# A change to a kernel

A Trainium2 kernel in raw Bass. Each change is traced through the code before it is run; then its result is given, and at the end why.

## The inputs

The reference program's inputs, by name, type and shape:

~~~text
L0_attn_x: float32 [32, 256, 128]
L0_attn_qkv_w: float32 [128, 384]
L0_attn_qkv_b: float32 [384]
L0_attn_rq_w: float32 [128, 32]
L0_attn_rq_b: float32 [32]
L0_attn_rkv_w: float32 [128, 64]
L0_attn_rkv_b: float32 [64]
L0_attn_rout_w: float32 [32, 128]
L0_attn_rout_b: float32 [128]
L0_attn_out_w: float32 [128, 128]
L0_attn_out_b: float32 [128]
L0_attn_gl_w: float32 [8, 1]
L0_attn_gr_w: float32 [8, 1]
L0_ffn_weight: float32 [128, 128]
L0_ffn_ln_gamma: float32 [128]
L0_ffn_ln_beta: float32 [128]
L1_attn_W_qkv: float32 [128, 384]
L1_attn_b_qkv: float32 [384]
L1_attn_W_out: float32 [128, 128]
L1_attn_b_out: float32 [128]
L1_attn_w_sur: float32 [128]
L1_attn_b_sur: float32 []
L1_attn_threshold: float32 []
L1_ffn_w1_w: float32 [512, 128]
L1_ffn_w1_s: float32 [512]
L1_ffn_w2_w: float32 [512, 128]
L1_ffn_w2_s: float32 [512]
L1_ffn_h1_w: float32 [512, 512]
L1_ffn_h1_s: float32 [512]
L1_ffn_h2_w: float32 [512, 512]
L1_ffn_h2_s: float32 [512]
L1_ffn_w3_w: float32 [128, 512]
L1_ffn_w3_s: float32 [128]
~~~

## The kernel

This version passes the check below. Parts that the changes do not touch are left out, as marked.

~~~python
from contextlib import ExitStack
import numpy as np
import concourse.bass as bass
from concourse import mybir
F32 = mybir.dt.float32
BF16 = mybir.dt.bfloat16
I32 = mybir.dt.int32
ALU = mybir.AluOpType
ACT = mybir.ActivationFunctionType
AX_X = mybir.AxisListType.X
P = 128
NB, T, D = 32, 256, 128
BLK = T // P
H, HD = 16, 8
HP = H // 2
NLAT, LH, LD = 64, 4, 32
POOL = T // NLAT
HID = 512
HC = HID // P
# ... lines 20 to 22 left out
MLO = 32
NM = H + LH
# ... lines 25 to 30 left out
SCOLS = H * T + H * P
UNIT = 2 * BANK
UNITS = SCOLS // UNIT
def shape_constants():
# ... lines 35 to 40 left out
    first = own | ((q == 0) & (k == 0))
# ... lines 42 to 64 left out
    rows = np.arange(P)[:, None, None] // NLAT
# ... lines 66 to 78 left out
    def __init__(self, sem, per=1, step=1, start=0):
        self.sem, self.per, self.step, self.start = sem, per, step, start
    def at(self, s, n=None):
        n = self.per if n is None else n
        each = self.per * self.step
        return s.t * each + (n * self.step + self.start - s.lag * each)
# ... lines 85 to 95 left out
class Run:
    def __init__(self, phase, t):
        self.phase, self.t = phase, t
        self.norm, self.first, self.middle, self.last, self.end, self.out = (Sequence(t, LAG[n]) if n in phase.stages else None for n in LAG)
    def before(self):
        if self.phase.trips > 1:
            return Run(self.phase, self.t - 1)
        return next(Run(p, self.t - 1) for p in PHASES if p.t0 <= self.t - 1 < p.t0 + p.trips)
class Buffer:
    def __init__(self, ap, uses, full, free):
        self.ap, self.uses, self.full, self.free = ap, uses, full, free
    def use(self, run, name):
        before = 0
# ... lines 109 to 116 left out
class Use:
    def __init__(self, buffer, count):
        self.ap, self.full, self.free, self.count = buffer.ap, buffer.full, buffer.free, count
    def wait_free(self, pe):
        pe.wait_ge(self.free, self.count + 1)
    def wait_full(self, eng):
# ... lines 123 to 129 stand in the diff
    ctx = ExitStack()
    with ctx:
        def sb(name, shape, dt=F32):
            return ctx.enter_context(nc.sbuf_tensor(name, list(shape), dt))
# ... lines 134 to 136 left out
        def sig(name, per=1, step=1, start=0):
            s = Signal(sem(name), per, step, start)
            if start:
                ahead.append(s)
            return s
        ident, ident_bf = sb("ident", [P, P]), sb("ident_bf", [P, P], BF16)
# ... lines 143 to 161 left out
        s1, s2, g1, g2 = (sb(n, [P, HC]) for n in ("s1", "s2", "g1", "g2"))
# ... lines 163 to 197 left out
        q_st = [sb(f"q_st{n}", [P, HP, 2, T], BF16) for n in range(2)]
        k_st = [sb(f"k_st{n}", [P, HP, T], BF16) for n in range(2)]
        v_st = [sb(f"v_st{n}", [P, BLK, H, 32]) for n in range(2)]
# ... lines 201 to 207 stand in the diff
        rsum, rrec = sb("rsum", [P, BLK * H]), sb("rrec", [P, BLK * H])
        lo_t = sb("lo_t", [2 * LD, T])
# ... lines 210 to 220 left out
        emb = sb("emb", [P, BLK, 2 * D])
# ... lines 222 to 229 left out
        x1res, spike = sb("x1res", [P, BLK, D]), sb("spike", [P, BLK])
        zmin, zsq, zsr, zd = (sb(n, [P, BLK * H]) for n in ("zmin", "zsq", "zsr", "zd"))
        prob1 = prob0[:].rearrange("p (h c) -> p h c", h=H)
        y1 = local
        hid1, hid2, hid3 = (sb(n, [P, HC, T]) for n in ("hid1", "hid2", "hid3"))
# ... lines 235 to 238 left out
        pm = ctx.enter_context(nc.psum_tensor("pm", [P, 2, BANK], F32))
        N, F, M, L, E, O = "norm", "first", "middle", "last", "end", "out"
# ... lines 241 to 251 stand in the diff
        score_banks = buffer("unit0", pu[:, 0, :], UNIT_USES[0]) | buffer("unit1", pu[:, 1, :], UNIT_USES[1]) | buffer("av", pav[:, :], AV_USES)
        misc_banks = buffer("misc0", pm[:, 0, :], MISC_USES[0]) | buffer("misc1", pm[:, 1, :], MISC_USES[1])
        unit = avuse = lambda run, n: score_banks[n].use(run, n)
        misc = lambda run, n: misc_banks[n].use(run, n)
# ... lines 256 to 267 left out
        xq_ready = sig("xq_ready", start=1)
        pooled_ready = sig("pooled_ready")
        hi_ready = [sig("hi_ready0"), sig("hi_ready1")]
        parts_ready = [sig("parts_ready0"), sig("parts_ready1")]
# ... lines 272 to 278 stand in the diff
        var1, rstd1, xn1_ready, x1res_ready = sig("var1"), sig("rstd1"), sig("xn1_ready"), sig("x1res_ready")
        imp_ready, eimp_ready = sig("imp_ready"), sig("eimp_ready")
        xs1_ready = sig("xs1_ready")
        mink_ready, exps_ready, emb_ready = (sig(n) for n in ("mink_ready", "exps_ready", "emb_ready"))
        v1_ready = sig("v1_ready")
        zmin_ready, zsr_ready, zsum_ready, zln_ready = (sig(n) for n in ("zmin_ready", "zsr_ready", "zsum_ready", "zln_ready"))
        sqrt_done, ln_done, exp1_done = sig("sqrt_done", UNITS), sig("ln_done", UNITS), sig("exp1_done")
        SUMMED_BY_POOL, SQUARED_LOG_BY_POOL = (0, 1, 2, 3, 4), (1, 3, 5)
        sum_done = [sig("sum_done_dve", UNITS - len(SUMMED_BY_POOL)), sig("sum_done_pool", len(SUMMED_BY_POOL))]
        hid2_ready, hid3_ready, xatt_ready, vst_ready = sig("hid2_ready"), sig("hid3_ready"), sig("xatt_ready"), sig("vst_ready")
        sq_done = [sig("sq_done_act", UNITS - len(SQUARED_LOG_BY_POOL)), sig("sq_done_pool", len(SQUARED_LOG_BY_POOL))]
# ... lines 290 to 296 stand in the diff
                self.eng, self.counter, self.seq, self.n = eng, counter, seq, 0
            def __call__(self, ins, after=None):
# ... lines 299 to 303 left out
            def end(self):
# ... lines 305 to 348 left out
        def _(sp):
# ... lines 350 to 357 left out
            for dst, src in loads:
                sp.dma_start(dst, src).then_inc(consts_in, 16)
            def stack(layer, s, run):
                sp.wait_ge(stacked[layer].sem, stacked[layer].at(s, 0))
                apart(sp)
                sp.wait_ge(parts_ready[layer].sem, parts_ready[layer].at(s))
                apart(sp)
                for side, cols in enumerate((slice(0, T), slice(T, 2 * T))):
                    for part in range(3):
                        slots = [n for n, pair in enumerate(SLOTS) if pair[side] == part]
                        step = slots[1] - slots[0]
                        sp.dma_start(scr[layer, side, :, slots[0]:slots[-1] + 1:step, :],
                                     bc(parts[:, part:part + 1, cols], [P, len(slots), T])).then_inc(scr_written[layer].sem, 16)
                sp.wait_ge(scr_written[layer].sem, scr_written[layer].at(s))
                apart(sp)
# ... lines 373 to 380 stand in the diff
                    sp.dma_start(q_st[layer][e * half:(e + 1) * half, :, e, :],
                                 scr[layer, 0].rearrange("(p e d) s t -> e (d s) p t", e=2, d=HD)[e]).then_inc(stacked[layer].sem, 16)
                sp.dma_start(k_st[layer][:], scr[layer, 1].rearrange("(p r) s t -> (r s) p t", p=HP)).then_inc(stacked[layer].sem, 16)
# ... lines 384 to 392 stand in the diff
                    sp.dma_start(out_seq[bass.ds(o.index(), 1)].rearrange("o p k d -> p (o k) d"), xold[:]).then_inc(out_done.sem, 16)
                if f:
                    stack(0, f, run)
                if a:
                    if f:
# ... lines 398 to 403 stand in the diff
        @block.vector
        def _(dve):
# ... lines 406 to 493 left out
            def split1(m, link):
                dve.wait_ge(hi_ready[1].sem, hi_ready[1].at(m))
                link(V.tensor_tensor(resid[:], qk_t[:], parts[:, 0, :], ALU.subtract))
                link(V.tensor_copy(parts[:, 1, :], resid[:]))
                V.tensor_tensor(parts[:, 2, :], resid[:], parts[:, 1, :], ALU.subtract).then_inc(parts_ready[1].sem, 1)
            def head_norm(layer, use, dst, link, extra=None):
# ... lines 500 to 519 left out
            def latent_projections(run, f):
                u = misc(run, "rqkv")
                u.wait_full(dve)
                V.tensor_scalar(rq_t[:], u.ap[0:LD, 0:T], b_rq[:], None, ALU.add).then_inc(rq_ready.sem, 1)
                V.tensor_scalar(rk_t[:], u.ap[0:LD, T:T + NLAT], 1.0 / POOL, b_rk[:], ALU.mult, ALU.add)
                last = V.scalar_tensor_tensor(rv[:], u.ap[:, T + NLAT:T + NLAT + LD], 1.0 / POOL, b_rv[:], ALU.mult, ALU.add)
                last.then_inc(u.free, 1)
                u.wait_drained(dve)
                V.tensor_tensor(rk_m[:], bc(rk_t[:].unsqueeze(1), [LD, LH, NLAT]), bc(lat_rows[:].unsqueeze(2), [LD, LH, NLAT]), ALU.mult).then_inc(rk_ready.sem, 1)
                V.tensor_tensor(rv_st[:, :, 0:LD], bc(rv[:].unsqueeze(1), [P, LH // 2, LD]), lat_cols[:], ALU.mult).then_inc(rv_ready.sem, 1)
            def values0(run, f):
                u = misc(run, "v")
                u.wait_full(dve)
                V.tensor_tensor(v_st[0][:, :, :, 0:VC], u.ap[:, 0:BLK * H * VC].rearrange("p (k h c) -> p k h c", k=BLK, c=VC),
                                bc(b_vg0[:].unsqueeze(1), [P, BLK, H, VC]), ALU.add).then_inc(u.free, 1)
            def latent_maxima(run):
                u = misc(run, "lmax")
# ... lines 537 to 547 stand in the diff
                V.tensor_copy(lo_t[:], u.ap[0:2 * LD, 0:T]).then_inc(u.free, 1)
            def latent_norm(run, link):
                u = misc(run, "loT")
                u.wait_full(dve)
                t = u.ap[:, 0:2 * 2 * LD].rearrange("p (k c) -> p k c", k=BLK)
                link(V.tensor_scalar(lsum[:], t[:, :, LD:LD + LH], 0.5, None, ALU.max))
                link(V.reciprocal(lrec[:], lsum[:]))
                V.tensor_tensor(lat[:].rearrange("p k (h d) -> p k h d", h=LH), t[:, :, 0:LD].rearrange("p k (h d) -> p k h d", h=LH),
                                bc(lrec[:].unsqueeze(3), [P, BLK, LH, LD // LH]), ALU.mult).then_inc(u.free, 1)
# ... lines 557 to 561 left out
            def attended(run, m, half):
                u = avuse(run, "av0")
                c = slice(half * BANK, (half + 1) * BANK)
                if half == 0:
                    dve.wait_ge(av0_half.sem, av0_half.at(m))
                else:
                    u.wait_full(dve)
                last = V.tensor_copy(o_t[:].rearrange("p v t -> p (v t)")[:, c], u.ap[:, c])
                if half:
                    last.then_inc(u.free, 1)
# ... lines 572 to 596 left out
            def importance(l, link):
                dve.wait_ge(xs1_ready.sem, xs1_ready.at(l))
                link(V.tensor_reduce(out=imp[:], in_=xs1, axis=AX_X, op=ALU.add))
                V.tensor_scalar(imp[:], imp[:], b_sur[:], None, ALU.add).then_inc(imp_ready.sem, 1)
# ... lines 601 to 623 left out
            def embedding(m, link):
# ... lines 625 to 632 left out
                V.tensor_scalar(e3[:, :, 0:1], ctime[:].unsqueeze(2), 0.5, None, ALU.mult).then_inc(emb_ready.sem, 1)
# ... lines 634 to 638 left out
            def clamp_minima(run):
                unit(run, f"min{UNITS - 1}").wait_drained(dve)
                V.tensor_scalar(zmin[:], zmin[:], MIN_COSH, None, ALU.max).then_inc(zmin_ready.sem, 1)
            def clamp_cosh(run, n):
                u = unit(run, f"min{n}")
                if run.end:
# ... lines 645 to 671 stand in the diff
                u = misc(run, "y1")
                dve.wait_ge(xatt_ready.sem, xatt_ready.at(e))
                u.wait_full(dve)
                V.tensor_tensor(xatt[:], u.ap[:, 0:T].rearrange("p (k d) -> p k d", k=BLK), xatt[:], ALU.add).then_inc(u.free, 1)
            def output(run, o):
# ... lines 677 to 679 left out
                misc(run.before(), "y1").wait_drained(dve)
                apart(dve)
                u.wait_full(dve)
                V.tensor_tensor(xold[:], u.ap[:, 0:T].rearrange("p (k d) -> p k d", k=BLK), xatt[:], ALU.add).then_inc(u.free, 1)
            def iteration(run):
# ... lines 685 to 688 left out
                def minima(*units):
                    for n in units:
                        if l:
                            heads_reduced(unit(run, f"min{n}"), n, zblocks, ALU.min, False)
                            clamp_cosh(run, n)
                def maxima(*units):
                    for n in units:
                        if f:
                            u = unit(run, f"max{n}")
# ... lines 698 to 721 stand in the diff
                    values0(run, f)
                if m:
# ... lines 724 to 766 stand in the diff
        @block.gpsimd
        def _(pool):
            G = nc.gpsimd
            RMAX, RADD = bass.bass_isa.ReduceOp.max, bass.bass_isa.ReduceOp.add
# ... lines 771 to 834 left out
            def importance_products(run, m):
                misc(run, "embT").wait_full(pool)
                G.tensor_tensor(xs1, xn1[:], bc(w_sur[:].unsqueeze(1), [P, BLK, D]), ALU.mult).then_inc(xs1_ready.sem, 1)
            def window(run, n):
# ... lines 839 to 847 left out
                else:
                    t = c.rearrange("p (h q) -> p h q", q=P)
                    G.affine_select(out=t, in_=t, compare_op=ALU.is_gt, fill=0.0, base=0,
                                    pattern=[[0, 8], [1, P]], channel_multiplier=-1).then_inc(masked0.sem, 1)
            def sum_cosh(l, n):
# ... lines 853 to 858 stand in the diff
                G.tensor_tensor(zs[:, c], zs[:, c], zs[:, c], ALU.mult).then_inc(sq_done[1].sem, 1)
            def attended_input(run, e):
                if run.out:
                    misc(run, "yffn").wait_drained(pool)
                    apart(pool)
                G.tensor_copy(xatt[:], x1res[:]).then_inc(xatt_ready.sem, 1)
            def residual1(run, l):
                if run.end:
                    pool.wait_ge(xatt_ready.sem, xatt_ready.at(run.end))
                G.tensor_tensor(x1res[:], x1[:], bc(b_out1[:].unsqueeze(1), [P, BLK, D]), ALU.add).then_inc(x1res_ready.sem, 1)
            def values1(run, l):
                pool.wait_ge(v1_ready.sem, v1_ready.at(l))
                if run.end:
                    avuse(run, "av1").wait_full(pool)
                apart(pool)
                G.tensor_copy(v_st[1][:, :, :, 0:HD], v_mid[:].rearrange("p k (h d) -> p k h d", d=HD)).then_inc(vst_ready.sem, 1)
            def iteration(run):
# ... lines 876 to 879 left out
                if l:
                    if run.end:
                        pool.wait_ge(vst_ready.sem, vst_ready.at(run.end))
                        apart(pool)
                    G.tensor_copy(v_mid[:], v_new[:]).then_inc(v1_ready.sem, 1)
# ... lines 885 to 892 stand in the diff
                    attended_input(run, e)
                if l:
# ... lines 895 to 898 left out
                if f:
                    clip_input(run, f)
                    pool.wait_ge(x_in.sem, x_in.at(f))
                    G.tensor_tensor(xres[:], x[:], bc(b_out0[:].unsqueeze(1), [P, BLK, D]), ALU.add).then_inc(xres_ready.sem, 1)
                squares(5)
                if a:
                    power(rs, ve, var0, rstd0, a)
# ... lines 906 to 915 stand in the diff
        @block.scalar
        def _(act):
            S = nc.scalar
            act.wait_ge(zeros_set, 1)
# ... lines 920 to 926 stand in the diff
            for n in range(2):
                last = S.activation(v_st[n][:].rearrange("p k h c -> p (k h) c")[:, :, HD], bc(minus1[:], [P, BLK * H]), ACT.Copy, scale=-1.0)
# ... lines 929 to 946 left out
            def hi_part(layer, other, s):
                if other:
                    act.wait_ge(scr_written[1 - layer].sem, scr_written[1 - layer].at(other))
                S.activation(parts[:, 0, :], qk_t[:], ACT.Copy).then_inc(hi_ready[layer].sem, 1)
            def operands0(run, f):
                u = misc(run, "qk")
                u.wait_full(act)
                if run.last:
                    act.wait_ge(parts_ready[1].sem, parts_ready[1].at(run.last))
                S.activation(qk_t[:, 0:T], u.ap[:, 0:T], ACT.Identity, bias=b_qk0[:, 0:1])
                S.activation(qk_t[:, T:2 * T], u.ap[:, T:2 * T], ACT.Identity, bias=b_qk0[:, 1:2]).then_inc(u.free, 1)
                u.wait_drained(act)
                hi_part(0, run.last, f)
# ... lines 960 to 965 stand in the diff
                S.activation(prob_l[:].rearrange("p a q -> p (a q)"), u.ap, ACT.Exp, scale=SCALE).then_inc(u.free, 1)
            def weights0(run, n):
                u = unit(run, f"exp{n}")
                u.wait_full(act)
                S.activation(prob0[:, n * UNIT:(n + 1) * UNIT], u.ap, ACT.Exp, scale=SCALE).then_inc(u.free, 1)
            def gate_exp(m):
                act.wait_ge(glog_ready.sem, glog_ready.at(m))
                S.activation(gexp[:], glog[:], ACT.Exp, scale=-1.0).then_inc(gexp_ready.sem, 1)
            def importance_exp(l):
                act.wait_ge(imp_ready.sem, imp_ready.at(l))
                S.activation(eimp[:], imp[:], ACT.Exp, scale=-1.0).then_inc(eimp_ready.sem, 1)
            def norm_exps(m, link):
                act.wait_ge(mink_ready.sem, mink_ready.at(m))
                link(S.activation(lnw[:], mink[:], ACT.Ln))
                S.activation(rnom[:], lnw[:], ACT.Exp, scale=-0.5)
                link(S.activation(nom[:], lnw[:], ACT.Exp, scale=0.5))
                S.activation(epos[:], nom[:], ACT.Exp)
                S.activation(eneg[:], nom[:], ACT.Exp, scale=-1.0).then_inc(exps_ready.sem, 1)
# ... lines 984 to 994 stand in the diff
                for n, c in enumerate(chunks):
                    o = n * BANK
                    last = S.activation(hid1[:, c, :], u.ap[:, o:o + T], ACT.Silu, scale=s1[:, c:c + 1])
                last.then_inc(sil_ready.sem, 1)
            def hidden(u, chunks, dst, g):
                u.wait_full(act)
                for n, c in enumerate(chunks):
                    last = S.activation(dst[:, c, :], u.ap[:, n * T:(n + 1) * T], ACT.Identity, scale=g[:, c:c + 1])
                last.then_inc(u.free, 1)
            def gelu(layer, done):
                flat = layer[:].rearrange("p c t -> p (c t)")
                S.activation(flat, flat, ACT.Gelu).then_inc(done.sem, 1)
# ... lines 1007 to 1009 left out
            def minima_root(l):
                act.wait_ge(zmin_ready.sem, zmin_ready.at(l))
                roots(zsq[:], zsr[:], zmin[:]).then_inc(zsr_ready.sem, 1)
            def root(run, l, n):
                c = slice(n * UNIT, (n + 1) * UNIT)
                unit(run, f"min{n}").wait_drained(act)
                roots(zc[:, c], zs[:, c], zc[:, c]).then_inc(sqrt_done.sem, 1)
# ... lines 1017 to 1028 left out
            def weights1(run, n):
# ... lines 1030 to 1039 left out
                S.activation(dst, u.ap.rearrange("p (h c) -> p h c", c=width), ACT.Exp, scale=-4.0 * SCALE).then_inc(u.free, 1)
# ... lines 1041 to 1043 left out
            def iteration(run):
                a, f, m, l, e, o = run.norm, run.first, run.middle, run.last, run.end, run.out
                link = links_of(act, act_link, run)
                def logs(*units):
                    for n in units:
                        if e:
                            log(e, n)
                            if n not in SQUARED_LOG_BY_POOL:
                                square_log(e, n)
# ... lines 1053 to 1129 stand in the diff
        @block.tensor
        def _(pe):
            PE = nc.tensor
# ... lines 1133 to 1188 left out
            def attend(use, layer, groups=range(4), m=None):
                first = lambda h: prob1[:, h, 0:T] if layer else prob0[:, h * T:(h + 1) * T]
# ... lines 1191 to 1207 left out
            def attended_t(use_t, layer):
                use_t.wait_free(pe)
                for k in range(BLK):
                    for v in range(4):
                        last = PE.transpose(use_t.ap[:, k * BANK + v * P:k * BANK + (v + 1) * P], o_t[:, v, k * P:(k + 1) * P], ident[:])
                last.then_inc(use_t.full, 1)
            def transposed(u, srcs):
                u.wait_free(pe)
# ... lines 1216 to 1226 stand in the diff
                misc(run, "xT").wait_drained(pe)
                u.wait_free(pe)
                PE.matmul(u.ap[:, 0:T], w_qkv0[:, 0:D], xn_t[:], start=True, stop=True)
                PE.matmul(u.ap[:, T:2 * T], w_qkv0[:, D:2 * D], xn_t[:], start=True, stop=True).then_inc(u.full, 1)
            def project_latent(run, f):
# ... lines 1232 to 1236 left out
                PE.matmul(u.ap[:, T + NLAT:T + NLAT + LD], pooled[:].rearrange("p a l -> p (a l)"), w_rkv[:, LD:2 * LD], start=True, stop=True).then_inc(u.full, 1)
# ... lines 1238 to 1243 left out
            def latent_scores(run, m):
                u = misc(run, "lmax")
                u.wait_free(pe)
                pe.wait_ge(rk_ready.sem, rk_ready.at(m))
                for k in range(BLK):
                    PE.matmul(u.ap[:, k * T:(k + 1) * T], rq_t[:, k * P:(k + 1) * P], rk_m[:].rearrange("p h l -> p (h l)"), start=(k == 0), stop=False)
                PE.matmul(u.ap, ident_bf[:], winl[:], start=False, stop=True).then_inc(u.full, 1)
# ... lines 1251 to 1307 left out
            def feed1(u, c, of):
                if c == of[0]:
                    u.wait_free(pe)
                w, o = slice(c * P, (c + 1) * P), (c - of[0]) * BANK
                PE.matmul(u.ap[:, o:o + T], w1t[:, w], xn1_t[:], start=True, stop=True)
                last = PE.matmul(u.ap[:, o + T:o + 2 * T], w2t[:, w], xn1_t[:], start=True, stop=True)
                if c == of[-1]:
                    last.then_inc(u.full, 1)
# ... lines 1316 to 1323 left out
            def feed_out(run, k):
                u = misc(run, "yffn")
                if k == 0:
                    u.wait_free(pe)
                c = slice(k * P, (k + 1) * P)
                for n in range(HC):
                    last = PE.matmul(u.ap[:, c], hid3[:, n, c], w3t[:, n, :], start=(n == 0), stop=(n == HC - 1))
                if k == BLK - 1:
                    last.then_inc(u.full, 1)
            def outputs_t(run):
                avuse(run, "avT1").wait_drained(pe)
                transposed(misc(run, "yT"), [y1[:, 0, :], y1[:, 1, :]])
# ... lines 1336 to 1343 left out
            def iteration(run):
                a, f, m, l, e, o = run.norm, run.first, run.middle, run.last, run.end, run.out
                maxima = lambda *units: [scores_by_query(unit(run, f"max{n}"), 0, n, (win0, win1)) for n in units if f]
                minima = lambda *units: [scores_by_query(unit(run, f"min{n}"), 1, n, (cau0,)) for n in units if l]
                transposes = lambda *units: [squares_by_key(run, unit(run, f"sub{n}"), e, n) for n in units if e]
                weights = lambda *units: [scores_by_key(unit(run, f"exp{n}"), n) for n in units if m]
                feed2 = lambda *chunks: feed(unit(run, "f2"), h1t, hid1, chunks, range(HC)) if l else None
                feed3 = lambda *chunks: feed(unit(run, "f3"), h2t, hid2, chunks, range(HC)) if e else None
                attend0 = lambda *groups: attend(avuse(run, "av0"), 0, groups, m) if m else None
                attend1 = lambda *groups: attend(avuse(run, "av1"), 1, groups) if e else None
                if m:
                    misc(run.before(), "mT").wait_drained(pe)
# ... lines 1356 to 1456 stand in the diff
       "L0_attn_rout_b", "L0_attn_out_w", "L0_attn_out_b", "L0_attn_gl_w", "L0_attn_gr_w", "L0_ffn_weight", "L0_ffn_ln_gamma",
       "L0_ffn_ln_beta", "L1_attn_W_qkv", "L1_attn_b_qkv", "L1_attn_W_out", "L1_attn_b_out", "L1_attn_w_sur", "L1_attn_b_sur",
# ... lines 1459 to 1478 left out
~~~

## The check

Each version is built for the chip and then run in the instruction-level simulator with its race detector on. The run must end, and the outputs must be finite and agree with the reference within bounds. A version can fail by a data race, a semaphore race, a deadlock, NaN or inf, wrong values, a read of memory that it has not written, or a refusal by the build. The simulator fills memory that was never written with NaN and refuses most reads of bytes that still belong to an earlier tile. The race detector takes semaphore waits and drains, with what follows from them, as order. Queue order serves between TensorE's matmuls and transposes, except in the row-tile case below; on another engine it does not order a compute instruction's write after an earlier compute instruction's read, whatever the distance. It also counts as data races, when nothing orders them, two engines on one PSUM bank and 32-partition quadrant, reads included; two matmuls from different row tiles of one tiling mode into one bank and quadrant; and two Pool instructions in which different Q7 cores both read or both write the same 16 partitions, the cores being counted from each operand's start partition. A wait on an engine's compute instruction covers its earlier compute instructions. Most reads of SBUF or PSUM bytes last written under another tensor's name are refused, padding included.

## Change 1, to the kernel above

~~~diff
--- before.py
+++ after.py
@@ -123,7 +123,7 @@
         eng.wait_ge(self.full, self.count + 1)
     def wait_drained(self, eng):
         eng.wait_ge(self.free, self.count + 2)
-DVE_LINKS = {"norm": 2, "first": 2, "middle": 20, "last": 8, "end": 8}
+DVE_LINKS = {"norm": 2, "first": 1, "middle": 27, "last": 1, "end": 6}
 def bc(ap, shape):
     return ap.to_broadcast(list(shape))
 def build(nc, A, out):
@@ -201,7 +201,6 @@
         rq_t, rk_t, rk_m = sb("rq_t", [LD, T]), sb("rk_t", [LD, NLAT]), sb("rk_m", [LD, LH, NLAT])
         rv, rv_st = sb("rv", [P, LD]), sb("rv_st", [P, LH // 2, 2 * LD])
         nmax = [sb("nmax0", [P, BLK, NM]), sb("nmax1", [P, BLK, H])]
-        nmax2 = [sb(f"nmax2_{n}", [P, BLK, P], BF16) for n in range(2)]
         m_t = [sb(f"m_t{n}", [P, T], BF16) for n in range(2)]
         prob_l = sb("prob_l", [P, LH // 2, T])
         o_t = sb("o_t", [P, 4, T])
@@ -241,11 +240,11 @@
         MAX, MIN, EXP, SUB = ([f"{n}{u}" for u in range(UNITS)] for n in ("max", "min", "exp", "sub"))
         EXP_ORDER = (0, 4, 1, 2, 5, 3)
         uses = lambda stage, names: [(stage, n) for n in names]
-        UNIT_USES = [uses(M, [EXP[0], EXP[2]]) + uses(L, MIN) + uses(F, MAX[0::2]) + uses(M, ["f1_0"]),
-                     uses(M, [EXP[4], EXP[5], EXP[3]]) + uses(E, ["f3"]) + uses(L, ["f2"]) + uses(F, MAX[1::2]) + uses(M, ["f1_2"])]
-        AV_USES = uses(M, [EXP[1], "av0", "avT0"]) + uses(E, SUB + ["av1", "avT1"])
-        MISC_USES = [[(M, "lexp"), (L, "embT"), (O, "yffn"), (M, "latT"), (F, "v"), (M, "mixT"), (M, "x1T"), (M, "qkv1b"), (F, "mT"), (E, "y1")],
-                     [(F, "xT"), (M, "lo"), (M, "loT"), (E, "mT1"), (F, "qk"), (M, "rem"), (F, "rqkv"), (M, "y0"), (M, "qkv1a"), (F, "lmax"), (E, "yT")]]
+        UNIT_USES = [uses(M, [EXP[0]]) + uses(L, MIN) + uses(F, MAX) + uses(M, ["f1_0"]),
+                     uses(M, [EXP[4], EXP[2], EXP[5], EXP[3]]) + uses(E, ["f3"] + SUB[1::2]) + uses(L, ["f2"]) + uses(M, ["f1_2"])]
+        AV_USES = uses(M, [EXP[1], "av0", "avT0"]) + uses(E, SUB[0::2] + ["av1", "avT1"])
+        MISC_USES = [[(M, "lexp"), (M, "lo"), (O, "yffn"), (E, "mT1"), (M, "rem"), (F, "rqkv"), (M, "y0"), (M, "qkv1a"), (M, "embT"), (F, "mT"), (E, "y1")],
+                     [(F, "xT"), (M, "loT"), (F, "qk"), (M, "latT"), (F, "v"), (M, "mixT"), (M, "x1T"), (M, "qkv1b"), (F, "lmax"), (E, "yT")]]
         def buffer(name, ap, users):
             one = Buffer(ap, users, sem(name + "_full"), sig(name + "_free", start=1).sem)
             return {n: one for _, n in users}
@@ -272,7 +271,7 @@
         scr_written = [sig("scr_written0", 6, 16), sig("scr_written1", 6, 16)]
         stacked = [sig("stacked0", 3, 16, start=1), sig("stacked1", 3, 16, start=1)]
         rq_ready, rk_ready, rv_ready = sig("rq_ready"), sig("rk_ready"), sig("rv_ready")
-        nmax_ready = [sig("nmax_ready0"), sig("nmax_ready1")]
+        squares_ready, shift_hi = sig("squares_ready"), [sig("shift_hi0"), sig("shift_hi1")]
         masked0, av0_half = sig("masked0", UNITS), sig("av0_half")
         glog_ready, gexp_ready = sig("glog_ready"), sig("gexp_ready")
         mixed_ready = sig("mixed_ready")
@@ -290,7 +289,7 @@
         sil_ready, hid1_ready = sig("sil_ready", 2), sig("hid1_ready")
         out_done = sig("out_done", 1, 16, start=1)
         dve_link = {N: sig("dve_norm", DVE_LINKS[N]), F: sig("dve_first", DVE_LINKS[F]), M: sig("dve_middle", DVE_LINKS[M]), L: sig("dve_last", DVE_LINKS[L]), E: sig("dve_end", DVE_LINKS[E])}
-        act_link = {L: sig("act_last", 2)}
+        act_link = {M: sig("act_middle", 2)}
         pool_link = {N: sig("pool_norm", 3), F: sig("pool_first", 2)}
         class Links:
             def __init__(self, eng, counter, seq):
@@ -373,8 +372,8 @@
                 if layer == 0 and run.middle is not None:
                     unit(run, f"exp{EXP_ORDER[-1]}").wait_full(sp)
                     apart(sp)
-                if layer == 1 and run.end is not None:
-                    unit(run.before(), f"min{UNITS - 1}").wait_full(sp)
+                if layer == 1 and run.last is not None:
+                    unit(run, f"min{UNITS - 1}").wait_full(sp)
                     apart(sp)
                 half = P // 2
                 for e in range(2):
@@ -384,9 +383,7 @@
             def load_x(i):
                 sp.dma_start(x[:], x_seq[bass.ds(i, 1)].rearrange("o p k d -> p (o k) d")).then_inc(x_in.sem, 16)
             def iteration(run):
-                a, f, l, o = run.norm, run.first, run.last, run.out
-                if l:
-                    stack(1, l, run)
+                a, f, m, o = run.norm, run.first, run.middle, run.out
                 if o:
                     misc(run, "yffn").wait_drained(sp)
                     apart(sp)
@@ -398,6 +395,8 @@
                         sp.wait_ge(xres_ready.sem, xres_ready.at(f))
                         apart(sp)
                     load_x(a.index())
+                if m:
+                    stack(1, m, run)
             sp.wait_ge(zeros_set, 3)
             phases(sp, iteration)
             sp.wait_ge(out_done.sem, out_done.at(Sequence(NB - 1, 0)))
@@ -537,11 +536,10 @@
                 u.wait_full(dve)
                 V.tensor_reduce(out=nmax[0][:, :, H:NM], in_=u.ap.rearrange("p (k h l) -> p k h l", k=BLK, l=NLAT), axis=AX_X, op=ALU.max,
                                 negate=True).then_inc(u.free, 1)
-            def split_maxima(run, f, link):
-                unit(run, f"max{UNITS - 1}").wait_drained(dve)
-                misc(run, "lmax").wait_drained(dve)
-                link(V.tensor_copy(nmax2[0][:, :, 0:NM], nmax[0][:]))
-                V.tensor_tensor(nmax2[0][:, :, MLO:MLO + NM], nmax[0][:], nmax2[0][:, :, 0:NM], ALU.subtract).then_inc(nmax_ready[0].sem, 1)
+            def shift_lo(run, name, layer, s):
+                u, rows = misc(run, name), NM if layer == 0 else H
+                dve.wait_ge(shift_hi[layer].sem, shift_hi[layer].at(s))
+                V.tensor_tensor(m_t[layer][MLO:MLO + rows, :], u.ap[0:rows, 0:T], m_t[layer][0:rows, :], ALU.subtract).then_inc(u.free, 1)
             def latent_out(run):
                 u = misc(run, "lo")
                 u.wait_full(dve)
@@ -645,27 +643,22 @@
                     done = sum_done[n in SUMMED_BY_POOL]
                     dve.wait_ge(done.sem, done.at(run.end, nth(n, SUMMED_BY_POOL)))
                 V.tensor_scalar(zc[:, n * UNIT:(n + 1) * UNIT], u.ap, MIN_COSH, None, ALU.max).then_inc(u.free, 1)
-            def sum_minima(l):
-                dve.wait_ge(zsr_ready.sem, zsr_ready.at(l))
-                V.tensor_tensor(zsr[:], zsq[:], zsr[:], ALU.add).then_inc(zsum_ready.sem, 1)
             def sum_cosh(l, n):
                 c = slice(n * UNIT, (n + 1) * UNIT)
                 dve.wait_ge(sqrt_done.sem, sqrt_done.at(l, n + 1))
                 V.tensor_tensor(zs[:, c], zc[:, c], zs[:, c], ALU.add).then_inc(sum_done[0].sem, 1)
-            def least_squares(l, link):
+            def least_squares(l):
                 dve.wait_ge(zln_ready.sem, zln_ready.at(l))
                 z3 = zd[:].rearrange("p (k h) -> p k h", k=BLK)
-                link(V.scalar_tensor_tensor(nmax[1][:], z3, -1.0, z3, ALU.mult, ALU.mult))
-                link(V.tensor_copy(nmax2[1][:, :, 0:H], nmax[1][:]))
-                V.tensor_tensor(nmax2[1][:, :, MLO:MLO + H], nmax[1][:], nmax2[1][:, :, 0:H], ALU.subtract).then_inc(nmax_ready[1].sem, 1)
+                V.scalar_tensor_tensor(nmax[1][:], z3, -1.0, z3, ALU.mult, ALU.mult).then_inc(squares_ready.sem, 1)
             def gated(run, m, name, chunks):
                 u = unit(run, name)
-                dve.wait_ge(sil_ready.sem, sil_ready.at(m, 1 if name == "f1_2" else 2))
+                dve.wait_ge(sil_ready.sem, sil_ready.at(m, 1 if name == "f1_0" else 2))
                 for n, c in enumerate(chunks):
                     o = n * BANK
                     last = V.scalar_tensor_tensor(hid1[:, c, :], u.ap[:, o + T:o + 2 * T], s2[:, c:c + 1], hid1[:, c, :], ALU.mult, ALU.mult)
                 last.then_inc(u.free, 1)
-                if name == "f1_0":
+                if name == "f1_2":
                     u.wait_drained(dve)
                     dve.sem_inc(hid1_ready.sem, 1)
             def attention_out(run, e):
@@ -698,24 +691,28 @@
                             heads_reduced(u, n, nblocks, ALU.max, True).then_inc(u.free, 1)
                 if e:
                     spikes(e, link[E])
-                    least_squares(e, link[E])
-                if l:
-                    embedding(l, link[L])
+                    least_squares(e)
+                minima(0)
                 if m:
                     latent_out(run)
+                minima(1)
                 if f:
                     pool_tokens(run, f, link[F])
-                if l:
-                    split1(l, link[L])
-                if m:
-                    latent_norm(run, link[M])
-                    attended(run, m, 0)
                 if o:
                     output(run, o)
                 if m:
+                    latent_norm(run, link[M])
+                if e:
+                    shift_lo(run, "mT1", 1, e)
+                if m:
+                    attended(run, m, 0)
+                minima(2)
+                if m:
                     attended(run, m, 1)
                     remote_bias(run)
-                minima(0)
+                if l:
+                    importance(l, link[L])
+                minima(3)
                 if m:
                     gated_norm(avuse(run, "avT0"), m, link[M])
                 if f:
@@ -724,43 +721,41 @@
                     mix(m, link[M])
                 if f:
                     latent_projections(run, f)
-                minima(1)
                 if m:
                     layer0_out(run, m)
                     moments(st1, mv1, ve1, x1, LN_EPS, var1, link[M])
-                if l:
-                    importance(l, link[L])
-                if m:
                     normed(xn1, x1, mv1, rs1, rstd1, m).then_inc(xn1_ready.sem, 1)
-                minima(2)
+                minima(4)
                 if m:
                     projections1(run, m, link[M])
-                minima(3)
-                if m:
                     sinh_series(m, link[M])
-                minima(4, 5)
+                minima(5)
                 if l:
                     clamp_minima(run)
+                if m:
+                    embedding(m, link[M])
                 if a:
                     dve.wait_ge(x_in.sem, x_in.at(a))
                     moments(st, mv, ve, x, LN_EPS, var0, link[N])
-                maxima(0, 1)
+                maxima(0)
+                if m:
+                    split1(m, link[M])
+                maxima(1, 2, 3)
+                if e:
+                    head_norm(1, avuse(run, "avT1"), y1, link[E], spike)
+                maxima(4)
                 if f:
                     latent_maxima(run)
-                maxima(2, 3, 4, 5)
-                if f:
-                    split_maxima(run, f, link[F])
-                if e:
-                    head_norm(1, avuse(run, "avT1"), y1, link[E], spike)
-                if l:
-                    sum_minima(l)
+                maxima(5)
+                if f:
+                    shift_lo(run, "mT", 0, f)
+                if m:
+                    gated(run, m, "f1_0", (0, 1))
+                    gated(run, m, "f1_2", (2, 3))
                 if e:
                     attention_out(run, e)
                 if l:
                     sum_cosh(l, 5)
-                if m:
-                    gated(run, m, "f1_2", (2, 3))
-                    gated(run, m, "f1_0", (0, 1))
                 for one in link.values():
                     one.end()
             phases(dve, iteration)
@@ -853,6 +848,9 @@
                 c = slice(n * UNIT, (n + 1) * UNIT)
                 pool.wait_ge(sqrt_done.sem, sqrt_done.at(l, n + 1))
                 G.tensor_tensor(zs[:, c], zc[:, c], zs[:, c], ALU.add).then_inc(sum_done[1].sem, 1)
+            def sum_minima(l):
+                pool.wait_ge(zsr_ready.sem, zsr_ready.at(l))
+                G.tensor_tensor(zsr[:], zsq[:], zsr[:], ALU.add).then_inc(zsum_ready.sem, 1)
             def square(l, n):
                 c = slice(n * UNIT, (n + 1) * UNIT)
                 pool.wait_ge(ln_done.sem, ln_done.at(l, n + 1))
@@ -885,8 +883,6 @@
                 for k, n in enumerate(EXP_ORDER):
                     if m:
                         window(run, n)
-                if l:
-                    importance_products(run, l)
                 if f:
                     split0(f, link[F])
                 if e:
@@ -906,10 +902,14 @@
                     normed(run, a)
                     power_again(a, link[N])
                     normed_again(a)
+                if m:
+                    importance_products(run, m)
                 sums(0, 1)
                 if l:
                     values1(run, l)
                 sums(2, 3, 4)
+                if l:
+                    sum_minima(l)
                 for one in link.values():
                     one.end()
             phases(pool, iteration)
@@ -920,7 +920,7 @@
             zeros = lambda shape: bc(zero[:], shape)
             for n in range(2):
                 S.activation(q_st[n][:].rearrange("p h e t -> p (h e t)"), zeros([P, HP * 2 * T]), ACT.Copy)
-                S.activation(nmax2[n][:].rearrange("p k c -> p (k c)"), zeros([P, BLK * P]), ACT.Copy)
+                S.activation(m_t[n][:], zeros([P, T]), ACT.Copy)
                 last = S.activation(v_st[n][:].rearrange("p k h c -> p (k h c)"), zeros([P, BLK * H * 32]), ACT.Copy)
             last.then_inc(zeros_set, 1)
             act.wait_ge(zeros_set, 2)
@@ -960,6 +960,10 @@
             def copied(u, dst, src):
                 u.wait_full(act)
                 S.activation(dst, src, ACT.Copy).then_inc(u.free, 1)
+            def shift_part(run, name, layer):
+                u, rows = misc(run, name), NM if layer == 0 else H
+                u.wait_full(act)
+                S.activation(m_t[layer][0:rows, :], u.ap[0:rows, 0:T], ACT.Copy).then_inc(shift_hi[layer].sem, 1)
             def latent_weights(run):
                 u = misc(run, "lexp")
                 u.wait_full(act)
@@ -984,11 +988,11 @@
             def operands1(run, m):
                 u = misc(run, "embT")
                 u.wait_full(act)
-                if run.middle:
-                    act.wait_ge(parts_ready[0].sem, parts_ready[0].at(run.middle))
+                if run.first:
+                    act.wait_ge(parts_ready[0].sem, parts_ready[0].at(run.first))
                 S.activation(qk_t[:], u.ap, ACT.Copy).then_inc(u.free, 1)
                 u.wait_drained(act)
-                hi_part(1, run.middle, m)
+                hi_part(1, run.first, m)
             def silu(run, m, name, chunks):
                 u = unit(run, name)
                 u.wait_full(act)
@@ -1053,77 +1057,76 @@
                 S.preload_act_table_set(LOG_EXP)
                 if e:
                     minima_log(e)
-                if l:
-                    norm_exps(l, link[L])
                 if m:
                     weights0(run, 0)
                     weights0(run, 4)
                     latent_weights(run)
                     weights0(run, 1)
+                    weights0(run, 2)
                 if f:
                     transposes0(run, f)
-                if m:
-                    weights0(run, 2)
-                if l:
-                    operands1(run, l)
                 if m:
                     weights0(run, 5)
                     weights0(run, 3)
                 if e:
-                    u = misc(run, "mT1")
-                    copied(u, m_t[1][:], u.ap.bitcast(BF16)[:, 0:T])
+                    shift_part(run, "mT1", 1)
+                if f:
+                    operands0(run, f)
                 logs(0)
-                if f:
-                    operands0(run, f)
                 if m:
                     u = misc(run, "latT")
                     copied(u, lat_t[:], u.ap[0:LD, 0:T])
-                logs(1, 2)
+                logs(1, 2, 3)
                 if m:
                     gate_exp(m)
-                logs(3, 4)
+                logs(4)
                 if m:
                     u = misc(run, "mixT")
                     copied(u, out_t[:], u.ap[:, 0:T])
+                logs(5)
                 if e:
                     weights1(run, 0)
-                logs(5)
-                if e:
                     hidden(unit(run, "f3"), range(HC), hid3, g2)
-                    weights1(run, 1)
                 if m:
                     u = misc(run, "x1T")
                     copied(u, xn1_t[:], u.ap[:, 0:T])
+                if e:
+                    weights1(run, 1)
+                    weights1(run, 2)
                 if l:
                     importance_exp(l)
-                if e:
-                    for n in range(2, UNITS):
+                if m:
+                    norm_exps(m, link[M])
+                if e:
+                    for n in range(3, UNITS):
                         weights1(run, n)
                 if l:
-                    minima_root(l)
-                    for n in range(2):
-                        root(run, l, n)
-                    hidden(unit(run, "f2"), range(HC), hid2, g1)
+                    root(run, l, 0)
+                    root(run, l, 1)
+                if m:
+                    operands1(run, m)
+                if l:
                     root(run, l, 2)
                 if e:
                     copied(avuse(run, "av1"), o_t[:].rearrange("p v t -> p (v t)"), pav[:, :])
                 if l:
                     for n in range(3, UNITS):
                         root(run, l, n)
-                if f:
-                    u = misc(run, "mT")
-                    copied(u, m_t[0][:], u.ap.bitcast(BF16)[:, 0:T])
+                    minima_root(l)
+                    hidden(unit(run, "f2"), range(HC), hid2, g1)
+                if f:
+                    shift_part(run, "mT", 0)
+                if e:
+                    gelu(hid3, hid3_ready)
+                if l:
+                    gelu(hid2, hid2_ready)
                 if e:
                     u = misc(run, "yT")
                     copied(u, out_t[:], u.ap[:, 0:T])
-                if l:
-                    gelu(hid2, hid2_ready)
-                if e:
-                    gelu(hid3, hid3_ready)
                 if m:
                     S.preload_act_table_set(SILU)
+                    silu(run, m, "f1_0", (0, 1))
                     silu(run, m, "f1_2", (2, 3))
-                    silu(run, m, "f1_0", (0, 1))
                 for one in link.values():
                     one.end()
             phases(act, iteration)
@@ -1216,11 +1219,11 @@
                 for n, src in enumerate(srcs):
                     last = PE.transpose(u.ap[:, n * P:(n + 1) * P], src, ident[:])
                 last.then_inc(u.full, 1)
-            def maxima_t(u, layer, s):
-                pe.wait_ge(nmax_ready[layer].sem, nmax_ready[layer].at(s))
-                u.wait_free(pe)
+            def maxima_t(u, layer):
+                u.wait_free(pe)
+                rows = NM if layer == 0 else H
                 for k in range(BLK):
-                    last = PE.transpose(u.ap.bitcast(BF16)[:, k * P:(k + 1) * P], nmax2[layer][:, k, :], ident_bf[:])
+                    last = PE.transpose(u.ap[0:rows, k * P:(k + 1) * P], nmax[layer][:, k, :], ident[:])
                 last.then_inc(u.full, 1)
             def project0(run):
                 u = misc(run, "qk")
@@ -1356,101 +1359,104 @@
                 weights(0, 4, 1)
                 if m:
                     latent_scores_t(run)
+                if l:
+                    pe.wait_ge(stacked[1].sem, stacked[1].at(l))
+                minima(0)
+                weights(2)
                 if f:
                     pe.wait_ge(xf_ready.sem, xf_ready.at(f))
                     transposed(misc(run, "xT"), [xn[:, 0, :], xn[:, 1, :], xf[:, 0, :], xf[:, 1, :]])
-                weights(2)
-                if l:
-                    pe.wait_ge(emb_ready.sem, emb_ready.at(l))
-                    transposed(misc(run, "embT"), [emb[:, 0, 0:D], emb[:, 1, 0:D], emb[:, 0, D:2 * D], emb[:, 1, D:2 * D]])
                 if m:
                     latent_attend(run, m)
+                minima(1)
                 weights(5)
                 if o:
                     pe.wait_ge(hid3_ready.sem, hid3_ready.at(o))
                     feed_out(run, 0)
+                    feed_out(run, 1)
+                weights(3)
                 if m:
                     latent_tokens(run)
-                weights(3)
-                if o:
-                    feed_out(run, 1)
-                if e:
-                    maxima_t(misc(run, "mT1"), 1, e)
+                if e:
+                    pe.wait_ge(squares_ready.sem, squares_ready.at(e))
+                    maxima_t(misc(run, "mT1"), 1)
                 attend0(0, 1)
                 if f:
                     project0(run)
+                minima(2)
+                if e:
+                    pe.wait_ge(hid2_ready.sem, hid2_ready.at(e))
+                feed3(0)
                 if m:
                     latent_back(run)
                 attend0(2, 3)
-                if e:
-                    pe.wait_ge(hid2_ready.sem, hid2_ready.at(e))
-                feed3(0)
                 if m:
                     latent_project(run)
+                feed3(1)
+                if m:
                     attended_t(avuse(run, "avT0"), 0)
-                feed3(1)
-                if l:
-                    pe.wait_ge(stacked[1].sem, stacked[1].at(l))
-                minima(0)
+                minima(3)
                 if f:
                     project_values0(run)
                     project_latent(run, f)
+                feed3(2)
                 transposes(0)
-                feed3(2)
                 if m:
                     mixed_t(run, m)
-                minima(1)
                 feed3(3)
                 if m:
                     layer0_out(run, m)
+                minima(4)
                 transposes(1)
-                minima(2)
-                if l:
-                    pe.wait_ge(hid1_ready.sem, hid1_ready.at(l))
                 if m:
                     pe.wait_ge(xn1_ready.sem, xn1_ready.at(m))
                     transposed(misc(run, "x1T"), [xn1[:, 0, :], xn1[:, 1, :]])
                 transposes(2)
                 if m:
                     project1(run)
-                feed2(0)
-                minima(3)
                 transposes(3)
-                feed2(1)
-                minima(4)
+                minima(5)
                 transposes(4)
-                feed2(2)
-                minima(5)
+                if m:
+                    pe.wait_ge(emb_ready.sem, emb_ready.at(m))
+                    transposed(misc(run, "embT"), [emb[:, 0, 0:D], emb[:, 1, 0:D], emb[:, 0, D:2 * D], emb[:, 1, D:2 * D]])
                 transposes(5)
-                feed2(3)
                 if f:
                     pe.wait_ge(stacked[0].sem, stacked[0].at(f))
-                maxima(0, 1)
-                if f:
-                    latent_scores(run, f)
+                maxima(0)
                 if e:
                     pe.wait_ge(vst_ready.sem, vst_ready.at(e))
                     pe.wait_ge(exp1_done.sem, exp1_done.at(e))
-                attend1(0)
+                attend1(0, 1)
+                maxima(1)
+                attend1(2, 3)
+                if l:
+                    pe.wait_ge(hid1_ready.sem, hid1_ready.at(l))
+                feed2(0)
                 maxima(2)
-                attend1(1)
+                feed2(1)
                 maxima(3)
-                attend1(2)
+                if e:
+                    attended_t(avuse(run, "avT1"), 1)
+                feed2(2)
                 maxima(4)
-                attend1(3)
+                feed2(3)
+                if f:
+                    latent_scores(run, f)
                 maxima(5)
+                if e:
+                    outputs_t(run)
+                if m:
+                    feed1(unit(run, "f1_0"), 0, (0, 1))
+                    feed1(unit(run, "f1_0"), 1, (0, 1))
+                if f:
+                    unit(run, "max5").wait_drained(pe)
+                    misc(run, "lmax").wait_drained(pe)
+                    maxima_t(misc(run, "mT"), 0)
                 if m:
                     feed1(unit(run, "f1_2"), 2, (2, 3))
                     feed1(unit(run, "f1_2"), 3, (2, 3))
-                if f:
-                    maxima_t(misc(run, "mT"), 0, f)
-                if e:
-                    attended_t(avuse(run, "avT1"), 1)
-                if m:
-                    feed1(unit(run, "f1_0"), 0, (0, 1))
-                    feed1(unit(run, "f1_0"), 1, (0, 1))
-                if e:
-                    outputs_t(run)
+                if e:
                     output(run)
             phases(pe, iteration)
 _IN = ["L0_attn_x", "L0_attn_qkv_w", "L0_attn_qkv_b", "L0_attn_rq_w", "L0_attn_rq_b", "L0_attn_rkv_w", "L0_attn_rkv_b", "L0_attn_rout_w",
~~~

### Trace

1. The hunks, in order.
- DVE_LINKS: first 2→1, middle 20→27, last 8→1, end 8→6. `act_link` moves from L to M.
- `nmax2` is dropped. `m_t` is zeroed by ACT and filled as hi rows (ACT) and lo rows (DVE, partition 32 up).
- UNIT_USES, AV_USES and MISC_USES are reshuffled.
- `nmax_ready` becomes `squares_ready` and `shift_hi`.
- SP: `stack(1, …)` moves to the middle stage, at the end.
- `sum_minima` moves from DVE to Pool. `embedding`, `split1`, `norm_exps`, `operands1` and `importance_products` move to the middle stage.
- `maxima_t` now transposes fp32 `nmax`. All engine orders change, f1_0 now precedes f1_2, and the gelu calls move ahead of the yT copy.

2. Link counts. `first` keeps one link after `split_maxima` goes. `last` was 8: importance 1, split1 2, so embedding 5. Middle becomes 20+5+2=27. `end` loses two in `least_squares`, giving 6. ACT's two are both in `norm_exps`. All agree.

3. Does PE order match the use lists?
- Unit0: exp0, min0-5, max0-5, f1_0; PE issues exactly that.
- Unit1: exp4, 2, 5, 3, f3, sub1, 3, 5, f2, f1_2; this matches.
- av: exp1, av0, avT0, sub0, 2, 4, av1, avT1; this matches.
- misc0 (lexp, lo, yffn, mT1, rem, rqkv, y0, qkv1a, embT, mT, y1) and misc1 (xT, loT, qk, latT, v, mixT, x1T, qkv1b, lmax, yT) also follow the printed calls. The bodies of some projections are left out.

4. Deadlock?
- DVE `minima(0)` needs stacked[1], written at the previous run's end. SP there waits for min5 of its own run and for `parts_ready[1]`, neither of which needs SP.
- `transposes(5)` sits behind `emb_ready`. Embedding needs `exps_ready`, and ACT runs `norm_exps` before `weights1(3)`. Of the `weights1` calls, sub3 and sub4 need only (1) and (2), which precede it.
- yffn is freed by `output`, before DVE needs loT.
- mT needs embT freed and lmax and max5 drained, all earlier.
- y1 needs mT freed by `shift_lo`, which precedes `attention_out`.
- No cycle is found in the printed lines.

5. The new shift. `maxima_t` writes [20, 256] or [16, 256] fp32 into one bank, from `nmax` with `ident`, both fp32. ACT copies rows 0.. after `wait_full`. DVE waits on `shift_hi`, then reads PSUM and one SBUF operand and writes SBUF from partition 32. Reads of the bank are ordered, and only DVE increments free. PE's `misc(run.before(), "mT").wait_drained(pe)` therefore covers both parts. The remaining rows hold ACT's zeros. `nmax[0]` is complete once max5 and lmax are drained; the next overwrite follows DVE's `shift_hi` wait, hence PE's read. This is legal and ordered.

6. `parts` and `qk_t` in the new order, layer 0 then layer 1. `operands0` waits `parts_ready[1].at(run.last)` and scr_written[1]. `operands1` waits both layer-0 signals at `run.first`. In a tail run without first, embT full comes from PE after `stacked[1].at(l)`, which follows the older scratch writes. Closed.

7. The removed DVE wait on `zsr_ready`: can `zmin` be overwritten early by the next run's `minima(0)`? DVE first runs `least_squares(e)`, waiting on `zln_ready`, set by ACT after the previous `minima_root`. Closed by that line. `zsr` goes to Pool and back through `zsum_ready`.

8. `xs1` now lives into the next run. `importance(l)` waits `xs1_ready` before both `normed(xn1, …)` and `embedding(m, …)`, and links its reduction. The aliasing of `xs1` is left out, but this order covers an overlap with `emb`.

9. The feed-forward layer on ACT: `hidden(unit(run, "f2"), range(HC), hid2, g1)` writes hid2 and increments f2's free. `gelu(hid2, hid2_ready)` then reads and rewrites all of hid2. `gelu` has no wait of its own, so what orders it after `hidden`?
- Before: PE ran `feed1(… "f1_2" …)`, whose `u.wait_free(pe)` on unit1 needs f2 freed, and only then mT and yT. ACT waited for mT or yT full ahead of gelu. That gave hidden → f2 free → PE → mT/yT full → gelu.
- After: PE runs f1_0 (unit0), waits max5 and lmax drained, transposes mT, and only then issues f1_2 on unit1. ACT runs hidden(f2), `shift_part(run, "mT", 0)`, gelu(hid3), gelu(hid2), and the yT copy last.

10. Does mT full imply hidden(f2) by another path? PE's waits before mT are unit0 free (DVE's max5), avT1 drained and lmax drained (DVE), and misc0 free, last incremented by ACT `operands1`, which precedes hidden(f2). DVE up to max5 waits on ACT for hi_ready[1] and exps, among others, all before hidden. Nothing observes f2's free except f1_2, and f1_2 full is first waited for in `silu`, after gelu. yT full would not help either, since outputs_t now precedes f1_2. No path exists.

11. The counterpart gelu(hid3): hidden(f3) frees unit1, PE's sub1 waits for that, and ACT `weights1(1)` waits sub1 full. That one is ordered.

12. Does ACT's queue order suffice for hid2? The Trainium skill calls ScalarE a strict FIFO but also reports stale same-engine reads after writes without a semaphore, for a ScalarE output too. It also notes that one intervening DVE op removed the staleness, so on a chip the distance may hide it. The check takes waits and drains as order, and no wait or drain links these two. The passing code puts `u.wait_drained(act)` or a link between such pairs in `operands0`, `operands1` and `norm_exps`. In the first run with last but no end, only `shift_part` lies between; in a tail run without first, only gelu(hid3). hid2 holds [128, 4, 256] of overlapping bytes.

13. Weighing. Buffers, links, the shift and the scratch all close, and no deadlock shows. The unordered pair on ACT, write hid2 then gelu(hid2), occurs in every run with the last stage and does not depend on timing. The doubt is whether the detector lets a read after a write pass on distance. The forecast is a data race on hid2.

Verdict before the run: it fails with a data race (chance of passing: 27 in 100).

### Result

The version failed with a data race.

~~~text
RaceCondition: Single-core race (core 0)
READ(hid2) without proper synchronization with prior op WRITE(hid2) which is Activation instruction #145, but this READ is only synchronized with Activation instructions through #134.
Prior Instruction I-3903 : ACT Activation wait:S[unit1_full]>=10 out=[dt.float32@hid2_set:[[1024, 128], [1, 256]]] in=[dt.float32@pu_set+1024:[[2048, 128], [1, 256]], 0, dt.float32@g1_set:[[4, 128], [1, 1]], 0] func=ActivationFunctionType.Identity 
Current Instruction I-3909 : ACT Activation out=[dt.float32@hid2_set:[[1024, 128], [1, 1024]]] in=[dt.float32@hid2_set:[[1024, 128], [1, 1024]], 0, 1, 0] func=ActivationFunctionType.Gelu  update:S[hid2_ready]++1
~~~

## Trying a fix

Step 9 found it, with step 12: I-3903, ACT instruction #145, is `hidden`'s write of chunk 0, I-3909 the Gelu on hid2, and ACT is synchronized only through #134. The repair needs a wait for f2's release before `gelu(hid2, hid2_ready)`, keeping the new order.

~~~diff
--- before.py
+++ after.py
@@ -1120,4 +1120,5 @@
                     gelu(hid3, hid3_ready)
                 if l:
+                    unit(run, "f2").wait_drained(act)
                     gelu(hid2, hid2_ready)
                 if e:
~~~

The last `hidden` activation increments unit1's free, so the wait covers all four chunk writes. In the reported run f2 is unit1's tenth use, so the wait is for 11. There DVE's next increment, for f1_2, follows PE's wait for that same release, so no semaphore race arises; the increment waited for comes from ACT's own earlier `hidden`, so no deadlock arises either. `gelu(hid3, hid3_ready)` is already ordered through sub1. The remaining risk is a later fault that the early stop hid, in left-out bodies or later phases. Chance of passing: 77 in 100.

The patched version passed the check.

The run confirms that the one wait on f2's release suffices for the check, and that no later fault was hidden behind the first; the patched version was not run on a chip. The patch cures the fault without undoing any part of the change. The pass also bears out that hid3 needs no wait of its own, which the forecast took from the left-out body of `weights1`.

## Why change 1 failed

The rule is the check's own: waits and drains are order, and queue distance on ACT is not.

In the passing kernel max1, or f1_2 in the run with a middle but no first stage, took unit1 after f2. PE waited for its free before mT and yT, and ACT waited for those before gelu. With the end stage a second path held: `hidden` of f2 preceded ACT's av1 copy, whose free PE awaits before avT1 and so yT. The change broke both.

On a chip harm is unclear: the Trainium skill reports stale same-engine reads without a semaphore, ScalarE's accumulator output included, but one intervening op removed it on DVE, and `shift_part` stands between here.

The trace in hindsight. The forecast before the first run was right, and steps 9 and 10 decided it. One clause of step 4 is false: `parts_ready[1]` and min5 do need SP. `operands1` waits for `scr_written[0]` of the same run when there is a first stage, and min5 follows PE's wait on `stacked[1]`. SP issues both before it reaches this `stack(1, m, run)`, so the conclusion of no cycle stands. Step 9 leaves out the av1 path, and that in the passing kernel max1, not f1_2, was the first to wait for f2's free when the first stage runs. Step 10's list of PE waits leaves out others, among them `exp1_done`, `vst_ready`, `stacked[0]` and `hid1_ready`, none of which comes after hidden(f2). Step 11 rests on the left-out body of `weights1`; the patched version, with no wait added for hid3, passed and bears it out. The first result settles step 13's doubt: distance on ACT does not order a read after a write for the detector. The patched version also bears out the conclusions of steps 4 to 8 for the simulator.

To carry over. When buffer uses and engine orders are reshuffled, check each pair of accesses to the same bytes on one engine other than TensorE, at least one of them a write, that has no wait of its own between them, and find which chain of waits or drains used to order the pair and whether it still comes between them.
